# Order of unit 1's first-half key projection against unit 0's attend stage on the tensor engine

A Trainium2 kernel in raw Bass, reviewed for correctness before it was run.

## The reference

~~~python
import numpy as np
import jax
import jax.numpy as jnp
def _softmax(x, axis=-1):
    return jax.nn.softmax(x, axis=axis)
def _gelu(x):
    return jax.nn.gelu(x, approximate=True)
def _silu(x):
    return jax.nn.silu(x)
def _sigmoid(x):
    return jax.nn.sigmoid(x)
def _layernorm(x, axis=-1, eps=1e-05):
    m = jnp.mean(x, axis=axis, keepdims=True)
    v = jnp.var(x, axis=axis, keepdims=True)
    return (x - m) / jnp.sqrt(v + eps)
def _scatter_add(tgt, idx, src, axis=0):
    return tgt.at[idx].add(src)
def _segment_sum(src, seg, n):
    return jax.ops.segment_sum(src, seg, n)
kernel_name = 'mk_cond_seq_d2_seqx_r2_87fb6e'
def setup_inputs(seed: int=0):
    np.random.seed(seed)
    _w = jnp.asarray
    def _rec_inputs():
        import jax
        import jax.numpy as jnp
        _rk = jax.random.key(seed)
        x = 7.22e-05 + 1 * jax.random.normal(jax.random.fold_in(_rk, 1), (8, 512, 512), jnp.float32)
        _lenS = 512 - jax.random.randint(jax.random.fold_in(_rk, 7), (8,), 0, max(1, 512 // 4) + 1, jnp.int32)
        _lenS2 = 512 - jax.random.randint(jax.random.fold_in(_rk, 8), (8,), 0, max(1, 512 // 4) + 1, jnp.int32)
        cond_2048 = 0.00782532 + 1.00527 * jax.random.normal(jax.random.fold_in(_rk, 11), (8, 1024), jnp.float32)
        _validS = jnp.arange(512)[None, :] < _lenS[:, None]
        _validS2 = jnp.arange(512)[None, :] < _lenS2[:, None]
        _causal = jnp.tril(jnp.ones((512, 512), dtype=bool))
        mask_BxSx1_fk1 = jnp.where(jnp.ones((8, 512, 1), dtype=bool), 1.0, 0.0).astype(jnp.float32)
        mask_BxS_ik0 = jnp.where(jnp.broadcast_to(_validS[:, :], (8, 512)), 0, 1).astype(jnp.int32)
        return (x, cond_2048, mask_BxSx1_fk1, mask_BxS_ik0)
    x, cond_2048, mask_BxSx1_fk1, mask_BxS_ik0 = _rec_inputs()
    def _L0_cond_setup():
        import jax, jax.numpy as jnp
        import numpy as np
        B, T, D, H, TE = (4, 1024, 512, 8, 1024)
        EPS = 1e-05
        def _ln(x, w, b):
            m = jnp.mean(x, axis=-1, keepdims=True)
            v = jnp.mean((x - m) ** 2, axis=-1, keepdims=True)
            return (x - m) * jax.lax.rsqrt(v + EPS) * w + b
        key = jax.random.key(seed)
        ks = jax.random.split(key, 16)
        s = 0.02
        inp = {'x': jax.random.normal(ks[0], (B, T, D), jnp.float32), 'emb': jax.random.normal(ks[1], (B, TE), jnp.float32), 'src_mask': (jax.random.uniform(ks[2], (B, T, 1)) > 0.2).astype(jnp.float32), 'num_head': H, 'ln_w': jnp.ones((D,), jnp.float32), 'ln_b': jnp.zeros((D,), jnp.float32), 'Wq': jax.random.normal(ks[3], (D, D), jnp.float32) * s, 'bq': jnp.zeros((D,), jnp.float32), 'Wk': jax.random.normal(ks[4], (D, D), jnp.float32) * s, 'bk': jnp.zeros((D,), jnp.float32), 'Wv': jax.random.normal(ks[5], (D, D), jnp.float32) * s, 'bv': jnp.zeros((D,), jnp.float32), 'W_emb': jax.random.normal(ks[6], (TE, 2 * D), jnp.float32) * s, 'b_emb': jnp.zeros((2 * D,), jnp.float32), 'ln2_w': jnp.ones((D,), jnp.float32), 'ln2_b': jnp.zeros((D,), jnp.float32), 'W_out': jax.random.normal(ks[7], (D, D), jnp.float32) * s, 'b_out': jnp.zeros((D,), jnp.float32)}
        return inp
    _L0_cond_all = _L0_cond_setup()
    _L0_cond_in = {k: v for k, v in _L0_cond_all.items() if k in ('ln_w', 'ln_b', 'Wq', 'bq', 'Wk', 'bk', 'Wv', 'bv', 'W_emb', 'b_emb', 'ln2_w', 'ln2_b', 'W_out', 'b_out')}
    del _L0_cond_all
    def _L1_cond_setup():
        import jax, jax.numpy as jnp
        import numpy as np
        H = 16
        LN_EPS = 1e-05
        def _layernorm(x, scale, bias):
            mu = jnp.mean(x, axis=-1, keepdims=True)
            var = jnp.var(x, axis=-1, keepdims=True)
            return (x - mu) * jax.lax.rsqrt(var + LN_EPS) * scale + bias
        key = jax.random.key(seed)
        ks = jax.random.split(key, 8)
        B, T, D, E = (4, 2048, 512, 1024)
        s = 0.02
        return {'x': jax.random.normal(ks[0], (B, T, D), jnp.float32), 'emb': jax.random.normal(ks[1], (B, E), jnp.float32), 'src_mask': jax.random.randint(ks[2], (B, T), 0, 2).astype(jnp.int32), 'norm_scale': jnp.ones((D,), jnp.float32), 'norm_bias': jnp.zeros((D,), jnp.float32), 'Wq': jax.random.normal(ks[3], (D, D), jnp.float32) * s, 'bq': jnp.zeros((D,), jnp.float32), 'Wk': jax.random.normal(ks[4], (D, D), jnp.float32) * s, 'bk': jnp.zeros((D,), jnp.float32), 'Wv': jax.random.normal(ks[5], (D, D), jnp.float32) * s, 'bv': jnp.zeros((D,), jnp.float32), 'film_emb_W': jax.random.normal(ks[6], (E, 2 * D), jnp.float32) * s, 'film_emb_b': jnp.zeros((2 * D,), jnp.float32), 'film_norm_scale': jnp.ones((D,), jnp.float32), 'film_norm_bias': jnp.zeros((D,), jnp.float32), 'film_out_W': jax.random.normal(ks[7], (D, D), jnp.float32) * s, 'film_out_b': jnp.zeros((D,), jnp.float32)}
    _L1_cond_all = _L1_cond_setup()
    _L1_cond_in = {k: v for k, v in _L1_cond_all.items() if k in ('norm_scale', 'norm_bias', 'Wq', 'bq', 'Wk', 'bk', 'Wv', 'bv', 'film_emb_W', 'film_emb_b', 'film_norm_scale', 'film_norm_bias', 'film_out_W', 'film_out_b')}
    del _L1_cond_all
    return {'x': x, 'cond_2048': cond_2048, 'mask_BxSx1_fk1': mask_BxSx1_fk1, 'mask_BxS_ik0': mask_BxS_ik0, 'L0_cond_ln_w': _L0_cond_in['ln_w'], 'L0_cond_ln_b': _L0_cond_in['ln_b'], 'L0_cond_Wq': _L0_cond_in['Wq'], 'L0_cond_bq': _L0_cond_in['bq'], 'L0_cond_Wk': _L0_cond_in['Wk'], 'L0_cond_bk': _L0_cond_in['bk'], 'L0_cond_Wv': _L0_cond_in['Wv'], 'L0_cond_bv': _L0_cond_in['bv'], 'L0_cond_W_emb': _L0_cond_in['W_emb'], 'L0_cond_b_emb': _L0_cond_in['b_emb'], 'L0_cond_ln2_w': _L0_cond_in['ln2_w'], 'L0_cond_ln2_b': _L0_cond_in['ln2_b'], 'L0_cond_W_out': _L0_cond_in['W_out'], 'L0_cond_b_out': _L0_cond_in['b_out'], 'L1_cond_norm_scale': _L1_cond_in['norm_scale'], 'L1_cond_norm_bias': _L1_cond_in['norm_bias'], 'L1_cond_Wq': _L1_cond_in['Wq'], 'L1_cond_bq': _L1_cond_in['bq'], 'L1_cond_Wk': _L1_cond_in['Wk'], 'L1_cond_bk': _L1_cond_in['bk'], 'L1_cond_Wv': _L1_cond_in['Wv'], 'L1_cond_bv': _L1_cond_in['bv'], 'L1_cond_film_emb_W': _L1_cond_in['film_emb_W'], 'L1_cond_film_emb_b': _L1_cond_in['film_emb_b'], 'L1_cond_film_norm_scale': _L1_cond_in['film_norm_scale'], 'L1_cond_film_norm_bias': _L1_cond_in['film_norm_bias'], 'L1_cond_film_out_W': _L1_cond_in['film_out_W'], 'L1_cond_film_out_b': _L1_cond_in['film_out_b']}
def reference(x, cond_2048, mask_BxSx1_fk1, mask_BxS_ik0, L0_cond_ln_w, L0_cond_ln_b, L0_cond_Wq, L0_cond_bq, L0_cond_Wk, L0_cond_bk, L0_cond_Wv, L0_cond_bv, L0_cond_W_emb, L0_cond_b_emb, L0_cond_ln2_w, L0_cond_ln2_b, L0_cond_W_out, L0_cond_b_out, L1_cond_norm_scale, L1_cond_norm_bias, L1_cond_Wq, L1_cond_bq, L1_cond_Wk, L1_cond_bk, L1_cond_Wv, L1_cond_bv, L1_cond_film_emb_W, L1_cond_film_emb_b, L1_cond_film_norm_scale, L1_cond_film_norm_bias, L1_cond_film_out_W, L1_cond_film_out_b):
    import jax
    import jax.numpy as jnp
    def _L0_cond_ref(x, emb, src_mask, num_head, ln_w, ln_b, Wq, bq, Wk, bk, Wv, bv, W_emb, b_emb, ln2_w, ln2_b, W_out, b_out):
        import jax, jax.numpy as jnp
        import numpy as np
        B, T, D, H, TE = (4, 1024, 512, 8, 1024)
        EPS = 1e-05
        def _ln(x, w, b):
            m = jnp.mean(x, axis=-1, keepdims=True)
            v = jnp.mean((x - m) ** 2, axis=-1, keepdims=True)
            return (x - m) * jax.lax.rsqrt(v + EPS) * w + b
        b, t, d = x.shape
        h = num_head
        dh = d // h
        xn = _ln(x, ln_w, ln_b)
        q = xn @ Wq + bq
        k = xn @ Wk + bk + (1.0 - src_mask) * -1000000.0
        q = jax.nn.softmax(q.reshape(b, t, h, dh), axis=-1)
        k = jax.nn.softmax(k.reshape(b, t, h, dh), axis=1)
        v = ((xn @ Wv + bv) * src_mask).reshape(b, t, h, dh)
        att = jnp.einsum('bnhd,bnhl->bhdl', k, v)
        y = jnp.einsum('bnhd,bhdl->bnhl', q, att).reshape(b, t, d)
        emb_out = (jax.nn.silu(emb) @ W_emb + b_emb)[:, None, :]
        scale, shift = jnp.split(emb_out, 2, axis=2)
        hh = _ln(y, ln2_w, ln2_b) * (1.0 + scale) + shift
        hh = jax.nn.silu(hh) @ W_out + b_out
        return x + hh
    def _L1_cond_ref(x, emb, src_mask, norm_scale, norm_bias, Wq, bq, Wk, bk, Wv, bv, film_emb_W, film_emb_b, film_norm_scale, film_norm_bias, film_out_W, film_out_b):
        import jax, jax.numpy as jnp
        import numpy as np
        H = 16
        LN_EPS = 1e-05
        def _layernorm(x, scale, bias):
            mu = jnp.mean(x, axis=-1, keepdims=True)
            var = jnp.var(x, axis=-1, keepdims=True)
            return (x - mu) * jax.lax.rsqrt(var + LN_EPS) * scale + bias
        B, T, D = x.shape
        dh = D // H
        xn = _layernorm(x, norm_scale, norm_bias)
        q = xn @ Wq + bq
        k = xn @ Wk + bk
        v = xn @ Wv + bv
        mask = (src_mask == 1)[:, :, None]
        k = jnp.where(mask, -jnp.inf, k)
        v = jnp.where(mask, 0.0, v)
        q = q.reshape(B, T, H, dh).transpose(0, 2, 1, 3)
        k = k.reshape(B, T, H, dh).transpose(0, 2, 1, 3)
        v = v.reshape(B, T, H, dh).transpose(0, 2, 1, 3)
        q = jax.nn.softmax(q, axis=-1)
        k = jax.nn.softmax(k, axis=2)
        attn = jnp.einsum('bhse,bhsd->bhed', k, v)
        y = jnp.einsum('bhtd,bhed->bhte', q, attn)
        y = y.transpose(0, 2, 1, 3).reshape(B, T, D)
        emb_out = jax.nn.silu(emb) @ film_emb_W + film_emb_b
        scale, shift = jnp.split(emb_out, 2, axis=-1)
        h = _layernorm(y, film_norm_scale, film_norm_bias) * (1.0 + scale[:, None, :]) + shift[:, None, :]
        h = jax.nn.silu(h) @ film_out_W + film_out_b
        return x + h
    x = _L0_cond_ref(x, cond_2048, mask_BxSx1_fk1, 8, L0_cond_ln_w, L0_cond_ln_b, L0_cond_Wq, L0_cond_bq, L0_cond_Wk, L0_cond_bk, L0_cond_Wv, L0_cond_bv, L0_cond_W_emb, L0_cond_b_emb, L0_cond_ln2_w, L0_cond_ln2_b, L0_cond_W_out, L0_cond_b_out)
    x = _L1_cond_ref(x, cond_2048, mask_BxS_ik0, L1_cond_norm_scale, L1_cond_norm_bias, L1_cond_Wq, L1_cond_bq, L1_cond_Wk, L1_cond_bk, L1_cond_Wv, L1_cond_bv, L1_cond_film_emb_W, L1_cond_film_emb_b, L1_cond_film_norm_scale, L1_cond_film_norm_bias, L1_cond_film_out_W, L1_cond_film_out_b)
    return x
_drawn_inputs = setup_inputs
def setup_inputs(seed=0):
    import zlib
    import numpy as np
    out = dict(_drawn_inputs(seed))
    spreads = {'L0_cond_ln_w': (1.0, 0.6),
     'L0_cond_ln_b': (0.0, 0.1),
     'L0_cond_bq': (0.0, 0.8),
     'L0_cond_bk': (0.0, 2.0),
     'L0_cond_bv': (0.0, 0.1),
     'L0_cond_b_emb': (0.0, 0.1),
     'L0_cond_ln2_w': (1.0, 0.2),
     'L0_cond_ln2_b': (0.0, 0.1),
     'L0_cond_b_out': (0.0, 0.1),
     'L1_cond_norm_scale': (1.0, 0.2),
     'L1_cond_norm_bias': (0.0, 0.1),
     'L1_cond_bq': (0.0, 0.296),
     'L1_cond_bk': (0.0, 2.0),
     'L1_cond_bv': (0.0, 0.1),
     'L1_cond_film_emb_b': (0.0, 0.1),
     'L1_cond_film_norm_scale': (1.0, 0.2),
     'L1_cond_film_norm_bias': (0.0, 0.305),
     'L1_cond_film_out_b': (0.0, 0.1)}
    factors = {'L0_cond_Wq': 8.0, 'L0_cond_Wk': 8.0}
    for name, (base, spread) in spreads.items():
        noise = np.random.default_rng([zlib.crc32(name.encode()), seed]).standard_normal(out[name].shape)
        drawn = base * np.exp(spread * noise) if base else spread * noise
        out[name] = jnp.asarray(drawn.astype(out[name].dtype))
    for name, factor in factors.items():
        out[name] = (out[name] * factor).astype(out[name].dtype)
    return out
~~~

## The kernel before

This version passed the check below.

Parts that the change does not touch are left out, as marked.

~~~python
from contextlib import ExitStack
import concourse.bass as bass
from concourse import mybir
P = 128
LAYERS = 2
B, S, D, E = 8, 512, 512, 1024
T = S // P
C = D // P
KE = E // P
UNITS = LAYERS * B
LAST = UNITS - 1
HEADS = (8, 16)
EPS = 1e-5
RING = 6
HALF = P // 2
UP = 2.0**13
X_UP = 2.0**11
NORM_MAX = float(D) ** 0.5 * 1.001
ONE = 2.0**15
LN_ONE = 10.397207708399179
MASK_ADD = 1e6
MASKED_OUT = -3e38
EXP_BITS = 0x7F800000
TINY = 2.0**-38
# ... lines 25 to 27 left out
ALU = mybir.AluOpType
ACT = mybir.ActivationFunctionType
AX_X = mybir.AxisListType.X
LN_W, LN_B, B_K, LN2_W, LN2_B, B_EMB = 0, 4, 8, 12, 16, 20
COLS = 28
V_BOUND, FILM = 4, 5
XR = 4
K_, V_, Q_, O_ = range(4)
PREPARED = ((K_, Q_, V_, O_), (K_, V_, Q_, O_))
Q_FIRST = (0, LAST)
PREP = 3
def layer_of(u):
    return u // B
def tiles_of(name, unit, which=range(4)):
# ... lines 42 to 54 left out
BANKS = {"K": (0, 1, 2, 3), "first": (4, 5, 0, 1), "second": (2, 3, 4, 5), "O": (2, 3, 0, 1), "Y": (2, 3, 4, 5), "next": (0, 1, 0, 1), "last": (2, 3, 4, 5)}
# ... lines 56 to 65 left out
PLACES = [place for u in range(UNITS + 1) for place in order(u)]
# ... lines 67 to 76 left out
def build(nc, x_d, emb_d, mask0_d, mask1_d, w_d, bias_d, wemb_d, cols_d, ident_d, blocks_d, out_d):
    with ExitStack() as ctx:
        def sb(name, shape, dt):
            return ctx.enter_context(nc.sbuf_tensor("sb_" + name, shape, dt))
        def sem(name):
            return ctx.enter_context(nc.semaphore(name))
        x = sb("x", [P, XR * T, D], F32)
        w_hi0 = [sb(f"w_hi{i}", [P, C, D], F16) for i in range(4)]
        w_lo0 = [sb(f"w_lo{i}", [P, C, D], F16) for i in range(4)]
        w_hi1 = sb("w_hi4", [P, 3, C, D], F16)
        w_lo1 = sb("w_lo4", [P, 3, C, D], F16)
# ... lines 88 to 158 left out
        ring_banks = ctx.enter_context(nc.psum_tensor("ring", [P, RING, 512], F32))
        ring = [ring_banks[:, i, :] for i in range(RING)]
        att_ps = ctx.enter_context(nc.psum_tensor("att_ps", [P, C, P], F32))
        film_ps = ctx.enter_context(nc.psum_tensor("film_ps", [P, 512], F32))
        film_d = nc.dram_tensor("film_rows", (LAYERS, B, 2, D), F32, kind="Internal").ap()
        mask_d = nc.dram_tensor("mask_terms", (LAYERS, B, S), F32, kind="Internal").ap()
        def bank(name, i, unit):
            return ring[bank_of(name, i, unit)]
        def y_at(t):
# ... lines 168 to 185 left out
        htok_f32 = htok[:].rearrange("p n t d -> p (n t d)").bitcast(F32).rearrange("p (t d) -> p t d", t=T)
        xt_hi, xt_lo = xt_parts[:, 0], xt_parts[:, 1]
        ht_hi, ht_lo = ht_parts[:, 0], ht_parts[:, 1]
        ht_f32 = ht_parts[:].rearrange("p n t c m -> p (n t c m)").bitcast(F32).rearrange("p (t d) -> p t d", t=T)
# ... lines 190 to 192 left out
        emb, emb_half, emb_tanh = (flat(att)[:, i * KE * B:(i + 1) * KE * B].rearrange("p (k b) -> p k b", k=KE) for i in range(3))
        film_part = [slice(c * 32, c * 32 + 32) for c in range(C)]
        def v_of(u):
            return {0: ht_f32, LAST: tok_f32.rearrange("p (t d) -> p t d", t=T)}.get(u, v_or_q)
# ... lines 197 to 205 left out
        def xt(u, t):
            return x[:, u % XR * T + t, :]
        w_hi = ([w[:] for w in w_hi0], [w_hi1[:, m] for m in range(3)] + [w_hi0[K_][:]])
        w_lo = ([w[:] for w in w_lo0], [w_lo1[:, m] for m in range(3)] + [w_lo0[K_][:]])
        stages = ((w_stage, v_parts, kt_or_y, w_stage), (w_stage, wemb, w_stage, wemb))
        film_w = [w[:].rearrange("p m c n -> p (m c n)").bitcast(F32).rearrange("p (k n) -> p k n", k=KE - 2) for w in (w_hi1, w_lo1)]
# ... lines 212 to 277 left out
        def freed_by(stage, unit):
            if stage == "V":
                return v_lo_ready if layer_of(unit) else v_biased
            return {"K": k_masked, "Q": q_exp, "O": x_new, "Y": y_scaled}[stage]
        block = ctx.enter_context(nc.Block())
# ... lines 283 to 285 left out
        def _(sp):
            def load_mask(u):
                if u == 1:
                    sp.wait_ge(mask_stored, 32)
                else:
                    sp.wait_ge(k_masked, 4 * (u - 1))
                sp.dma_start(mask_add[:, u % 2, :], mask_d[layer_of(u), u % B:u % B + 1, :].broadcast_to([P, S])).then_inc(mask_loaded, 16)
            def load_w(layer, m):
                if m == O_:
# ... lines 295 to 313 left out
            def load_rows(u):
                layer = layer_of(u)
                sp.wait_ge(film_stored, 64 * (layer + 1))
                sp.dma_start(rows_now[:], film_d[layer, u % B:u % B + 1].broadcast_to([P, 2, D])).then_inc(rows_loaded, 16)
# ... lines 318 to 342 left out
            def turn_x(u, j):
                sp.wait_ge(done["V" if u in Q_FIRST else "Q"], 4 * u + 2 * j + 2)
                for out, source, ready, turned in ((xt_hi, flat_x[0], xp_hi_ready, xt_hi_ready), (xt_lo, flat_x[1], xp_lo_ready, xt_lo_ready)):
                    turn(out[:, 2 * j:2 * j + 2].rearrange("p t c m -> p (t c) m"), source[:, 2 * j * D:2 * (j + 1) * D],
                         ready, 4 * u + 2 * j + 2, turned)
# ... lines 348 to 416 left out
            for unit, tiles, new, count in ((LAST - 1, (0, 1), x_new, 4 * LAST - 2), (LAST - 1, (2, 3), x_added, 2), (LAST, (0,), x_added, 3),
                                            (LAST, (1,), x_added, 4), (LAST, (2,), x_new, 4 * LAST - 1), (LAST, (3,), x_new, 4 * LAST)):
                lo, hi = tiles[0], tiles[-1] + 1
                sp.wait_ge(new, count)
                sp.dma_start(out_d[unit % B, lo * P:hi * P, :].rearrange("(t p) d -> p t d", p=P), xu(unit)[:, lo:hi, :]).then_inc(out_stored, 16)
            sp.wait_ge(out_stored, 16 * (UNITS - 2 + 6))
        @block.tensor
        def _(pe):
            def take_bank(name, i, unit):
                users = previous_users((name, i, unit))
                for stage, n, owner in users:
# ... lines 428 to 432 left out
                elif unit == 0 and name == "Q":
                    pe.wait_ge(shift_folded, folded(0, Q_))
                return bank(name, i, unit)
            def product(out, pairs, at=()):
                for n, (lhs, rhs) in enumerate(pairs):
                    for place, other in at:
                        if n == place:
                            other()
                    last = nc.tensor.matmul(out, lhs, rhs, start=(n == 0), stop=(n == len(pairs) - 1))
                return last
            def split_pairs(lhs_hi, lhs_lo, rhs_hi, rhs_lo):
                return [p for c in range(C) for p in ((lhs_hi(c), rhs_hi(c)), (lhs_hi(c), rhs_lo(c)), (lhs_lo(c), rhs_hi(c)))]
            def first_keys():
                hi, lo = w_hi[0][K_], w_lo[0][K_]
                outs = []
                for i in range(C):
                    outs.append(take_bank("K", i, 0).rearrange("p (t m) -> p t m", t=T))
                    for c in range(C):
                        if i == 0:
                            pe.wait_ge(w_hi_ready, c + 1)
                            pe.wait_ge(x0_hi_ready, T)
                        nc.tensor.matmul(outs[i], hi[:, c, i * P:i * P + P], xt_hi[:, :, c, :], start=(c == 0), stop=False)
                shift_parts(0, Q_)
                pe.wait_ge(x0_lo_ready, T)
                for i in range(C):
                    for c in range(C):
                        nc.tensor.matmul(outs[i], hi[:, c, i * P:i * P + P], xt_lo[:, :, c, :], start=False, stop=False)
                    if i == 1:
                        sum_w(0, Q_)
                for i in range(C):
                    for c in range(C):
                        if i == 0:
                            pe.wait_ge(w_ready[0], c + 1)
                        last = nc.tensor.matmul(outs[i], lo[:, c, i * P:i * P + P], xt_hi[:, :, c, :], start=False, stop=(c == C - 1))
                    last.then_inc(done["K"], 1)
                    if i == 1:
                        shift_sums(0, K_)
                shift_sums(0, Q_)
                shift_parts(0, V_)
                sum_w(0, V_)
            def project_keys(u, tiles=range(C), between=lambda i: None):
                hi, lo = w_hi[layer_of(u)][K_], w_lo[layer_of(u)][K_]
                for i in tiles:
                    f = slice(i * P, i * P + P)
                    out = take_bank("K", i, u).rearrange("p (t m) -> p t m", t=T)
                    product(out, split_pairs(lambda c: hi[:, c, f], lambda c: lo[:, c, f],
                                             lambda c: xt_hi[:, :, c, :], lambda c: xt_lo[:, :, c, :])).then_inc(done["K"], 1)
                    between(i)
            def keys_by_halves(u):
                hi, lo = w_hi[layer_of(u)][K_], w_lo[layer_of(u)][K_]
                if u == 1:
                    pe.wait_ge(first_rows_ready, C)
                outs = [take_bank("K", i, u).rearrange("p (t m) -> p t m", t=T) for i in range(2)]
                pe.wait_ge(xt_hi_ready, 32 * u - 16)
                pe.wait_ge(xt_lo_ready, 32 * u - 16)
                for i in range(2):
                    f = slice(i * P, i * P + P)
                    for c in range(C):
                        for n, (w, xs) in enumerate(((hi, xt_hi), (hi, xt_lo), (lo, xt_hi))):
                            nc.tensor.matmul(outs[i][:, 0:2, :], w[:, c, f], xs[:, 0:2, c, :], start=(c == n == 0), stop=False)
                pe.wait_ge(xt_hi_ready, 32 * u)
                for i in range(2):
                    f = slice(i * P, i * P + P)
                    for c in range(C):
                        for w in (hi, lo):
                            nc.tensor.matmul(outs[i][:, 2:4, :], w[:, c, f], xt_hi[:, 2:4, c, :], start=False, stop=False)
                pe.wait_ge(xt_lo_ready, 32 * u)
                for i in range(2):
                    f = slice(i * P, i * P + P)
                    for c in range(C):
                        last = nc.tensor.matmul(outs[i][:, 2:4, :], hi[:, c, f], xt_lo[:, 2:4, c, :], start=False, stop=(c == C - 1))
                    last.then_inc(done["K"], 1)
            def project_tokens(name, unit, m, a_hi, a_lo, tiles=range(T), between=lambda i: None, at=()):
                hi, lo = w_hi[layer_of(unit)][m], w_lo[layer_of(unit)][m]
                for i in tiles:
                    out = take_bank(name, i, unit)
                    product(out, split_pairs(lambda c: a_hi[:, i, c, :], lambda c: a_lo[:, i, c, :],
                                             lambda c: hi[:, c, :], lambda c: lo[:, c, :]), at).then_inc(done[name], 1)
                    between(i)
            def output(unit, tiles=range(T), between=lambda i: None, at=()):
                project_tokens("O", unit, O_, ht_hi, ht_lo, tiles, between, at)
            def ln2_in_rows():
                pe.wait_ge(cols_loaded, 16)
                for layer in range(LAYERS):
                    for n, at in enumerate((LN2_W, LN2_B)):
                        for c in range(C):
                            column = cols[:, layer, at + c:at + c + 1].broadcast_to([P, 32])
                            out = ring[5][film_part[c], (2 * layer + n) * P:(2 * layer + n) * P + P]
                            last = nc.tensor.matmul(out, column, ident[:], start=True, stop=True)
                last.then_inc(ln2_turned, 1)
            def film_product(layer, half):
                if layer:
                    pe.wait_ge(h_ready, 8)
                else:
                    pe.wait_ge(emb_ready, 1)
                pe.wait_ge(film_w_loaded[layer][half], 32)
                out = film_at(half)
                for c in range(C):
                    at = B_EMB + C * half + c
                    nc.tensor.matmul(out[film_part[c], :], cols[:, layer, at:at + 1].broadcast_to([P, 32]), ident[:], start=True, stop=False)
                for k in range(KE):
                    for c in range(C):
                        last = nc.tensor.matmul(out[film_part[c], :], emb_wide[:, k, :], film_w_at(half, k)[:, c * P:c * P + P],
                                                start=False, stop=(k == KE - 1))
                last.then_inc(film_half, 1)
            def bound_film(layer):
                pe.wait_ge(film_peak, layer + 1)
                nc.tensor.matmul(sum_at(FILM), ones[:], peak[:, layer, FILM:FILM + 1], start=True, stop=True).then_inc(film_bounded, 1)
            def first_rows():
                pe.wait_ge(film_ready, 1)
                pe.wait_ge(q_exp, 4)
                for c in range(C):
                    at = c % 2 * 2 * P
                    last = nc.tensor.matmul(ring[c // 2][:, at:at + 2 * P], ident[:, 32 * c:32 * c + 1].broadcast_to([P, P]),
                                            film[:].rearrange("p n e -> p (n e)"), start=True, stop=True)
                last.then_inc(first_rows_spread, 1)
            def sum_w(layer, m):
# ... lines 550 to 552 left out
                if m == V_:
                    nc.tensor.matmul(sum_at(V_BOUND), ones[:], peak[:, layer, V_BOUND:V_BOUND + 1], start=True, stop=True)
                nc.tensor.matmul(sum_at(m), ones[:], peak[:, layer, m:m + 1], start=True, stop=True).then_inc(w_summed, 1)
            def shift_parts(layer, m):
                if m != K_:
# ... lines 558 to 564 left out
                for c in range(C):
                    if (layer, m) == (0, K_):
                        pe.wait_ge(wk_loaded[c], 16)
                    column = cols[:, layer, LN_B + c:LN_B + c + 1].broadcast_to([P, 32])
                    last = nc.tensor.matmul(out[c * 32:c * 32 + 32, :], column, stages[layer][m][:, c, :], start=True, stop=True)
                last.then_inc(shift_part, 1)
            def shift_sums(layer, m):
                pe.wait_ge(shift_copied, folded(layer, m))
                out, rows = shift_at(layer, m), shift_rows(layer, m)
                if (layer, m) in ((0, K_), (1, K_), (1, V_)):
                    for c in range(C):
                        last = nc.tensor.matmul(out[:, c:c + 1], rows[:, c * P:c * P + P], ones[:, 0:1], start=True, stop=True)
                else:
                    last = nc.tensor.matmul(out, ones[:], rows, start=True, stop=True)
                last.then_inc(shift_summed, 1)
            def pairs_of_heads(c, pairs):
                for n, (lhs, rhs) in enumerate(pairs):
                    for j in range(2):
                        g = slice(j * HALF, j * HALF + HALF)
                        last = nc.tensor.matmul(att_ps[g, c, g], lhs[:, g], rhs[:, g], start=(n == 0), stop=(n == len(pairs) - 1))
                return last
            def attention(u):
# ... lines 587 to 591 left out
                for c in range(C):
                    f = slice(c * P, c * P + P)
                    k_parts = (lambda t: tile(kt_hi, c, t), lambda t: tile(kt_lo, c, t))
                    v_parts_t = (lambda t: v_hi[:, t, f], lambda t: v_lo[:, t, f])
                    left, right = (k_parts, v_parts_t) if layer_of(u) == 0 else (v_parts_t, k_parts)
                    last = pairs_of_heads(c, split_pairs(*left, *right))
                last.then_inc(att_summed, 1)
            def first_attention():
                pe.wait_ge(kt_hi_ready, 16)
                pe.wait_ge(kt_lo_ready, 16)
                for tiles in (range(T - 1), (T - 1,)):
                    pe.wait_ge(v_lo_ready, tiles[-1] + 1)
                    for c in range(C):
                        f = slice(c * P, c * P + P)
                        for t in tiles:
                            pairs = ((tile(kt_hi, c, t), v_hi[:, t, f]), (tile(kt_hi, c, t), v_lo[:, t, f]), (tile(kt_lo, c, t), v_hi[:, t, f]))
                            for n, (lhs, rhs) in enumerate(pairs):
                                for j in range(2):
                                    g = slice(j * HALF, j * HALF + HALF)
                                    last = nc.tensor.matmul(att_ps[g, c, g], lhs[:, g], rhs[:, g], start=(c == t == n == 0),
                                                            stop=(c == C - 1 and t == T - 1 and n == 2))
                last.then_inc(att_summed, 1)
            def attend(u):
                pe.wait_ge(qt_hi_ready, 16 * (u + 1))
                if u not in Q_FIRST:
                    pe.wait_ge(att_lo_ready, att_count(u))
                for pair in ((0, 1), (2, 3)):
                    take_bank("Y", pair[0], u)
                    for t in pair:
                        for c in range(C):
                            if u in Q_FIRST and t == 0:
                                pe.wait_ge(att_lo_ready, (att_count(u - 1) if u else 0) + c + 1)
                            for n, part in enumerate((att_hi, att_lo)):
                                for j in range(2):
                                    g = slice(j * HALF, j * HALF + HALF)
                                    nc.tensor.matmul(y_at(t)[:, j, c * HALF:c * HALF + HALF], tile(qt_hi, t, c)[g, :], part[g, c, g],
                                                     start=(t % 2 == c == n == 0), stop=False)
                    if pair[0] == 0:
                        pe.wait_ge(qt_lo_ready, 16 * (u + 1))
                    for t in pair:
                        for c in range(C):
                            for j in range(2):
                                g = slice(j * HALF, j * HALF + HALF)
                                last = nc.tensor.matmul(y_at(t)[:, j, c * HALF:c * HALF + HALF], tile(qt_lo, t, c)[g, :], att_hi[g, c, g],
                                                        start=False, stop=(t == pair[1] and c == C - 1))
                        last.then_inc(done["Y"], 1)
            def first_unit():
                def with_q(i):
                    if i % 2 == 0:
                        film_product(0, i // 2)
                    elif i == 1:
                        shift_sums(0, V_)
                first_keys()
                pe.wait_ge(q0_ready, 1)
                project_tokens("Q", 0, Q_, xt_hi, xt_lo, between=with_q)
                pe.wait_ge(w_ready[0], 8)
                project_tokens("V", 0, V_, xt_hi, xt_lo, (0, 1, 2))
                project_tokens("V", 0, V_, xt_hi, xt_lo, (3,), at=((4, lambda: bound_film(0)),))
                first_rows()
                first_attention()
                attend(0)
                sum_w(0, O_)
            def step(u):
                shifted = PREPARED[1][u - PREP] if PREP <= u < PREP + 3 else None
                def with_q(i):
                    if u == 2 and i < 2:
                        film_product(1, i)
                    if shifted is not None and i == 0:
                        pe.wait_ge(h_ready, 4 * u)
                        shift_parts(1, shifted)
                    elif shifted is not None and i == 2:
                        shift_sums(1, shifted)
                def with_o(i):
                    if u == 2 and i == 3:
                        bound_film(1)
                    if PREP <= u < PREP + 4 and i == 3:
                        sum_w(1, PREPARED[1][u - PREP])
                if u == B:
                    pe.wait_ge(w_ready[1], 1)
                keys_by_halves(u)
                project_keys(u, (2, 3))
                if u == B:
                    pe.wait_ge(w_ready[1], 2)
                project_tokens("V", u, V_, xt_hi, xt_lo)
                if u == B:
                    pe.wait_ge(w_ready[1], 3)
                project_tokens("Q", u, Q_, xt_hi, xt_lo, between=with_q)
                if shifted is not None:
                    pe.wait_ge(shift_folded, folded(1, shifted))
                pe.wait_ge(h_ready, 4 * u)
                attention(u)
                if u == 1:
                    pe.wait_ge(o0_ready, 1)
                if u == B + 1:
                    pe.wait_ge(w_ready[1], 4)
                pe.wait_ge(ht_hi_ready, 16 * u)
                pe.wait_ge(ht_lo_ready, 16 * u)
                output(u - 1, between=with_o)
                attend(u)
            def last_unit(u):
                keys_by_halves(u)
                project_keys(u, (2, 3))
                project_tokens("Q", u, Q_, xt_hi, xt_lo)
                project_tokens("V", u, V_, xt_hi, xt_lo)
                pe.wait_ge(ht_hi_ready, 16 * u)
                pe.wait_ge(ht_lo_ready, 16 * u)
# ... lines 698 to 704 left out
            def turn_h(t):
# ... lines 706 to 712 left out
                for c in range(C):
                    last = nc.tensor.transpose(out[:, c * P:c * P + P], kt_or_y[:, t, c * P:c * P + P], ident[:])
                last.then_inc(h_turned, 1)
            def last_output(t, at=()):
# ... lines 717 to 720 left out
            pe.wait_ge(mask_rows_loaded, 16)
            nc.tensor.transpose(att_ps[:, 0, 0:B * T], mask_rows[0], ident[0:B * T, 0:B * T]).then_inc(mask_turned, 1)
            for t in range(T):
                if t == 2:
# ... lines 725 to 729 left out
                for c in range(C):
                    turned = nc.tensor.transpose(ring[t][:, c * P:c * P + P], k_or_qt[:, t, c * P:c * P + P], ident[:])
                turned.then_inc(x0_turned, 1)
            shift_parts(0, K_)
# ... lines 734 to 743 left out
        def _(dve):
# ... lines 745 to 752 left out
            def power(layer, n, end=None, step=1):
                at = (slice(None), layer, slice(n, n + 1 if end is None else end, step))
                link(nc.vector.tensor_scalar(scale_down[at].bitcast(I32), peak_all[at].bitcast(I32), EXP_BITS, None, ALU.bitwise_and))
                link(nc.vector.tensor_scalar(scale_up[at].bitcast(I32), scale_down[at].bitcast(I32), EXP_BITS, None, ALU.bitwise_xor))
# ... lines 757 to 837 left out
            def first_x_low(t):
                dve.wait_ge(x0_hi_ready, t + 1)
                nc.vector.tensor_tensor(xt_lo[:, t], ring[t].rearrange("p (c m) -> p c m", c=C), xt_hi[:, t], ALU.subtract
                                        ).then_inc(x0_lo_ready, 1)
            def split_low(m):
                for c in range(C):
                    dve.wait_ge(w_hi_ready, 4 * prepared(0, m) - C + c + 1)
                    nc.vector.scalar_tensor_tensor(out=w_lo[0][m][:, c, :], in0=stages[0][m][:, c, :], scalar=ln_up[:, 0, m, c:c + 1],
                                                   in1=w_hi[0][m][:, c, :], op0=ALU.mult, op1=ALU.subtract).then_inc(w_ready[0], 1)
            def rows_of_film(layer):
                dve.wait_ge(film_half, 2 * layer + 2)
# ... lines 849 to 872 left out
            def x_statistics(pair):
                lo, hi = 2 * pair, 2 * pair + 2
                for t in range(lo, hi):
                    dve.wait_ge(x0_loaded[t], 16)
                    nc.vector.bn_stats(x_stats[:, t, :], xt(0, t)).then_inc(x_stats_ready, 1)
                wait_here(x_stats_ready, hi, 4)
                for t in range(lo, hi):
                    nc.vector.bn_aggr(x_mean_var[:, t, :], x_stats[:, t, :]).then_inc(x_mv_ready, 1)
                dve.wait_ge(x_mv_ready, hi)
                nc.vector.tensor_scalar(x_var[:, lo:hi], x_mean_var[:, lo:hi, 1], EPS, X_UP**-2, ALU.add, ALU.mult).then_inc(x_var_ready, 1)
            def x_affine(pair):
                lo, hi = 2 * pair, 2 * pair + 2
                dve.wait_ge(x_rstd_ready, pair + 1)
                nc.vector.scalar_tensor_tensor(out=x_add[:, lo:hi], in0=x_mean_var[:, lo:hi, 0], scalar=-1.0, in1=x_rstd[:, lo:hi],
                                               op0=ALU.mult, op1=ALU.mult).then_inc(x_affine_ready, 1)
            def masked_keys(u, i):
# ... lines 889 to 892 left out
                wait_here(done["K"], 4 * u + i + 1, i)
                nc.vector.tensor_tensor_reduce(k_or_qt[:, i, :], bank("K", i, u), mask_add[:, u % 2, :], scale_down[:, layer_of(u), K_:K_ + 1],
                                               -3.4e38, ALU.add, ALU.max, k_max[:, i:i + 1]).then_inc(k_masked, 1)
            def key_shift(u):
                bias_k = cols[:, layer_of(u), B_K:B_K + C]
                dve.wait_ge(k_masked, 4 * (u + 1))
                nc.vector.tensor_tensor(k_top[:], k_max[:], bias_k, ALU.add).then_inc(k_top_ready, 1)
# ... lines 900 to 913 left out
            def values(u, t):
                layer = layer_of(u)
                dve.wait_ge(done["V"], 4 * u + t + 1)
                down = scale_down[:, layer, V_:V_ + 1]
                if layer:
                    dve.wait_ge(v_hi_ready, 4 * u + t + 1)
                    nc.vector.scalar_tensor_tensor(out=v_lo[:, t, :], in0=bank("V", t, u), scalar=down, in1=v_hi[:, t, :],
                                                   op0=ALU.mult, op1=ALU.subtract).then_inc(v_lo_ready, 1)
                else:
                    if u:
                        dve.wait_ge(xp_lo_ready, 4 * (u + 1))
                    nc.vector.scalar_tensor_tensor(out=v_of(u)[:, t, :], in0=bank("V", t, u), scalar=down, in1=bias_v[:],
                                                   op0=ALU.mult, op1=ALU.add).then_inc(v_biased, 1)
            def by_head(a, u):
                return a.rearrange("p (h e) -> p h e", h=HEADS[layer_of(u)])
            def wide(a, u):
                heads = HEADS[layer_of(u)]
                return a[:, 0:heads].unsqueeze(2).broadcast_to([P, heads, D // heads])
            def queries(u, t):
                layer, heads = layer_of(u), HEADS[layer_of(u)]
                here = bank("Q", t, u)
                dve.wait_ge(done["Q"], 4 * u + t + 1)
                nc.vector.scalar_tensor_tensor(out=here, in0=here, scalar=scale_down[:, layer, Q_:Q_ + 1],
# ... lines 937 to 941 left out
            def mask_attention(u):
                layer = layer_of(u)
                dve.wait_ge(att_summed, u + 1)
                if u == 0:
# ... lines 946 to 957 left out
            def query_sums(u, tiles=range(T)):
                layer, heads = layer_of(u), HEADS[layer_of(u)]
                for t in tiles:
                    dve.wait_ge(q_exp, 4 * u + t + 1)
                    nc.vector.tensor_reduce(q_sum[:, t, 0:heads], by_head(q[:, t, :], u), AX_X, ALU.add).then_inc(q_summed, 1)
            def query_recip(u):
                layer, heads = layer_of(u), HEADS[layer_of(u)]
                dve.wait_ge(q_summed, 4 * (u + 1))
                nc.vector.tensor_scalar(q_sum[:, :, 0:heads], q_sum[:, :, 0:heads], y_up[:, layer:layer + 1], None, ALU.mult
# ... lines 967 to 973 left out
            def residual(unit, t):
                layer = layer_of(unit)
                dve.wait_ge(x_biased, 4 * (unit + 1))
                dve.wait_ge(done["O"], 4 * unit + t + 1)
                nc.vector.scalar_tensor_tensor(out=xt(unit, t), in0=bank("O", t, unit), scalar=down_o[:, layer:layer + 1],
                                               in1=xt(unit, t), op0=ALU.mult, op1=ALU.add).then_inc(x_new, 1)
            def attended(u, t):
                half = HEADS[layer_of(u)] // 2
                here = y_at(t).rearrange("p j (s e) -> p j s e", s=half)
                recip = q_recip[:, t, 0:2 * half].rearrange("p (j s) -> p j s", j=2).unsqueeze(3).broadcast_to([P, 2, half, C * HALF // half])
# ... lines 984 to 988 left out
            def y_moments(u, tiles):
                lo, hi = tiles[0], tiles[-1] + 1
                wait_here(y_stats_ready, 4 * u + hi, 5)
                for t in tiles:
                    nc.vector.bn_aggr(y_mean_var[:, t, :], y_stats[:, t, :]).then_inc(y_mv_ready, 1)
                dve.wait_ge(y_mv_ready, 4 * u + hi)
                nc.vector.tensor_scalar(y_var[:, lo:hi], y_mean_var[:, lo:hi, 1], EPS, None, ALU.add).then_inc(y_var_ready, 1)
            def centre(unit, t):
                if unit:
# ... lines 998 to 1174 left out
        def _(act):
            def scale_of(layer, m, c):
                return scale_up[:, layer, m:m + 1] if m == O_ else ln_up[:, layer, m, c:c + 1]
            def split_high(m):
                act.wait_ge(w_scale_ready, prepared(0, m))
                for c in range(C):
                    nc.scalar.activation(w_hi[0][m][:, c, :], stages[0][m][:, c, :], ACT.Copy, scale=scale_of(0, m, c)).then_inc(w_hi_ready, 1)
            def scale_and_split(layer, m):
                act.wait_ge(w_scale_ready, prepared(layer, m))
# ... lines 1184 to 1194 left out
            def high_weight(layer, m, n, c):
                act.wait_ge(w_scaled, n + c + 1)
                nc.scalar.copy(w_hi[layer][m][:, c, :], stages[layer][m][:, c, :]).then_inc(w_hi_ready, 1)
            def copy_shift(layer, m):
                act.wait_ge(shift_part, folded(layer, m))
# ... lines 1200 to 1252 left out
            def tanh_of(unit, t):
                layer = layer_of(unit)
                act.wait_ge(z_ready, 4 * unit + t + 1)
                if t >= 2:
# ... lines 1257 to 1277 left out
            def high_values(u, tiles):
                layer = layer_of(u)
                if u > 1:
                    act.wait_ge(x_squared, 4 * min(u + 1, LAST))
# ... lines 1282 to 1284 left out
                for t in tiles:
                    if u == LAST and t < 2:
                        act.wait_ge(done["V"], 4 * u + t + 1)
                        nc.scalar.activation(v_of(u)[:, t, :], bank("V", t, u), ACT.Copy, scale=scale_down[:, layer, V_:V_ + 1]
                                             ).then_inc(v_full, 1)
                        act.wait_ge(v_full, t + 1)
                        nc.scalar.copy(v_hi[:, t, :], v_of(u)[:, t, :]).then_inc(v_hi_ready, 1)
                    elif layer:
                        act.wait_ge(done["V"], 4 * u + t + 1)
                        nc.scalar.activation(v_hi[:, t, :], bank("V", t, u), ACT.Copy, scale=scale_down[:, layer, V_:V_ + 1]
                                             ).then_inc(v_hi_ready, 1)
                    else:
# ... lines 1297 to 1301 left out
            def exponent_of_queries(u, t):
                act.wait_ge(q_centred, 4 * u + t + 1)
                if layer_of(u):
                    act.wait_ge(xp_lo_ready, 4 * min(u + 1, LAST))
                elif u:
                    act.wait_ge(v_lo_ready, 4 * u + t + 1)
                nc.scalar.activation(q[:, t, :], bank("Q", t, u), ACT.Exp, bias=ln_one[:]).then_inc(q_exp, 1)
            def halve_queries(u, t):
                if t == 0:
# ... lines 1311 to 1406 left out
            def scale_output(unit, t, n):
                act.wait_ge(done["O"], 4 * unit + t + 1)
                if n == 0:
                    act.wait_ge(q_summed, 4 * UNITS)
                    act.wait_ge(q_lo_ready, 4 * UNITS)
                layer = layer_of(unit)
                nc.scalar.activation(v_or_q[:, n, :], bank("O", t, unit), ACT.Copy, scale=down_o[:, layer:layer + 1]).then_inc(o_scaled, 1)
            def last_high_h(t):
                act.wait_ge(h_turned, t + 1)
# ... lines 1416 to 1424 left out
            for pair in range(2):
# ... lines 1426 to 1429 left out
                for t in range(2 * pair, 2 * pair + 2):
                    act.wait_ge(x0_turned, t + 1)
                    nc.scalar.copy(xt_hi[:, t], ring[t].rearrange("p (c m) -> p c m", c=C)).then_inc(x0_hi_ready, 1)
            act.wait_ge(ln2_turned, 1)
            nc.scalar.copy(ln2_rows[:].rearrange("p l n e -> p (l n e)"), ring[5]).then_inc(ln2_ready, 1)
# ... lines 1435 to 1598 left out
_W = (("L0_cond_Wk", "L0_cond_Wv", "L0_cond_Wq", "L0_cond_W_out"),
      ("L1_cond_Wk", "L1_cond_Wv", "L1_cond_Wq", "L1_cond_film_out_W"))
_ROWS = (("L0_cond_bv", "L0_cond_bq", "L0_cond_b_out"),
         ("L1_cond_bv", "L1_cond_bq", "L1_cond_film_out_b"))
_WEMB = ("L0_cond_W_emb", "L1_cond_film_emb_W")
_COLS = (("L0_cond_ln_w", "L0_cond_ln_b", "L0_cond_bk", "L0_cond_ln2_w", "L0_cond_ln2_b", "L0_cond_b_emb"),
         ("L1_cond_norm_scale", "L1_cond_norm_bias", "L1_cond_bk", "L1_cond_film_norm_scale",
          "L1_cond_film_norm_bias", "L1_cond_film_emb_b"))
def kernel(**inputs):
# ... lines 1608 to 1628 left out
    ap = {k[3:]: nc.dram_tensor(k, v.shape, mybir.dt.from_np(v.dtype), kind="ExternalInput").ap() for k, v in arrays.items()}
    out = nc.dram_tensor("out_0", (B, S, D), F32, kind="ExternalOutput").ap()
# ... lines 1631 to 1636 left out
~~~

## The change

The first-half key matmuls, which cover token tiles 0 and 1 of feature tiles 0 and 1, become a function of their own, `keys_of_first_half(u, i)`. For unit 1 they are issued between `first_attention()` and `attend(0)`, so that the tensor engine has work while the transposed queries and the split attention matrix of unit 0 are prepared. `keys_by_halves(1)` later adds the second half onto the same two open PSUM banks. All later units keep the old order.

~~~diff
--- before.py
+++ after.py
@@ -477,20 +477,25 @@
                     out = take_bank("K", i, u).rearrange("p (t m) -> p t m", t=T)
                     product(out, split_pairs(lambda c: hi[:, c, f], lambda c: lo[:, c, f],
                                              lambda c: xt_hi[:, :, c, :], lambda c: xt_lo[:, :, c, :])).then_inc(done["K"], 1)
                     between(i)
-            def keys_by_halves(u):
+            def keys_of_first_half(u, i):
                 hi, lo = w_hi[layer_of(u)][K_], w_lo[layer_of(u)][K_]
                 if u == 1:
                     pe.wait_ge(first_rows_ready, C)
-                outs = [take_bank("K", i, u).rearrange("p (t m) -> p t m", t=T) for i in range(2)]
+                out = take_bank("K", i, u).rearrange("p (t m) -> p t m", t=T)
                 pe.wait_ge(xt_hi_ready, 32 * u - 16)
                 pe.wait_ge(xt_lo_ready, 32 * u - 16)
-                for i in range(2):
-                    f = slice(i * P, i * P + P)
-                    for c in range(C):
-                        for n, (w, xs) in enumerate(((hi, xt_hi), (hi, xt_lo), (lo, xt_hi))):
-                            nc.tensor.matmul(outs[i][:, 0:2, :], w[:, c, f], xs[:, 0:2, c, :], start=(c == n == 0), stop=False)
+                f = slice(i * P, i * P + P)
+                for c in range(C):
+                    for n, (w, xs) in enumerate(((hi, xt_hi), (hi, xt_lo), (lo, xt_hi))):
+                        nc.tensor.matmul(out[:, 0:2, :], w[:, c, f], xs[:, 0:2, c, :], start=(c == n == 0), stop=False)
+            def keys_by_halves(u):
+                hi, lo = w_hi[layer_of(u)][K_], w_lo[layer_of(u)][K_]
+                outs = [bank("K", i, u).rearrange("p (t m) -> p t m", t=T) for i in range(2)]
+                if u > 1:
+                    keys_of_first_half(u, 0)
+                    keys_of_first_half(u, 1)
                 pe.wait_ge(xt_hi_ready, 32 * u)
                 for i in range(2):
                     f = slice(i * P, i * P + P)
                     for c in range(C):
@@ -648,8 +653,10 @@
                 project_tokens("V", 0, V_, xt_hi, xt_lo, (0, 1, 2))
                 project_tokens("V", 0, V_, xt_hi, xt_lo, (3,), at=((4, lambda: bound_film(0)),))
                 first_rows()
                 first_attention()
+                keys_of_first_half(1, 0)
+                keys_of_first_half(1, 1)
                 attend(0)
                 sum_w(0, O_)
             def step(u):
                 shifted = PREPARED[1][u - PREP] if PREP <= u < PREP + 3 else None
~~~

## The check

The check is the build for the chip, then a run in the instruction-level simulator with its race detector on. The run must end, and the outputs must be finite and agree with the reference within bounds. The ways it can end:

A. it passes
B. a data race: two accesses to the same memory (SBUF, PSUM or DRAM) that nothing orders, a PSUM bank conflict among them
C. a semaphore race: a wait that different increments can meet, or an increment or clear that is not ordered with a wait and can change what the wait sees
D. deadlock or hang: instructions wait on each other for ever, whether the build finds the cycle, the simulator stops, or the run times out
E. NaN or inf turns up in an output or on the way
F. wrong values: finite, but they differ from the reference by more than the check allows
G. a read of memory that was never written or still holds another tile's data, or an access out of bounds
H. the build refuses the kernel: no space, an operand or instruction that the hardware rules do not allow, or a check of the builder such as low-precision accumulation
I. the chip stops the program with an error

## The review, before the run

**New PE order.** It is now `first_rows`, `first_attention`, K(1,0) and K(1,1) first halves, `attend(0)`, `sum_w(0, O_)`, then the second halves in `step(1)`. The matmul set, operands and flags are unchanged. The order for u = 1 and the time of its waits move.

**Banks 0 and 1, earlier users.** With unit 0 query-first, Q uses "first": (4, 5, 0, 1), so Q(0,2) and Q(0,3) were the last projections there. `take_bank` waits for `q_exp`, and `first_rows` has already waited for `q_exp` 4. `first_rows` then writes `ring[c // 2]`, which is banks 0 and 1. Its readers are covered by `pe.wait_ge(first_rows_ready, C)`, which moved with the code and stands before the first matmul. Safe.

**Open groups across `attend(0)`.** On trn2 a start flag clears written-bits over a whole bank in the quadrants it touches (the Trainium skill, "PSUM — Partial Sum Buffer"). A start in bank 0 or 1 between the halves would therefore clear the written-bits of the groups left open there.
- `attend(0)` uses "Y": (2, 3, 4, 5), so it is disjoint.
- `sum_w(0, O_)` writes `sum_at(O_)`, whose definition is not shown. `first_keys` calls `sum_w(0, Q_)` while K groups in banks 0 to 3 are open, and `sum_at` is indexed only by number, so it very probably lies outside those banks.
- The second half uses `start=False` on columns 2:4, whose bits were cleared by the first half's start, so it overwrites and then accumulates as before.

**Bank bookkeeping.** `keys_by_halves` now uses `bank` instead of `take_bank`. For u > 1, `keys_of_first_half(u, 0)` and `(u, 1)` take both banks just before. For u = 1 they were taken in `first_unit`. Each runs exactly once per unit, the last unit included. `done["K"]` still rises only in the second half, so `masked_keys` cannot read early, and the count stays at 4 per unit.

**Operands.** The waits are `xt_hi_ready` and `xt_lo_ready` >= 32 - 16 = 16. `turn_x(0, 0)` supplies 16 each after `done["V"]` >= 2, and V(0) is already issued on PE. The read covers `xs[:, 0:2]`, while `turn_x(0, 1)` writes tiles 2:4. The next overwrite, `turn_x(1, 0)`, waits for Q of unit 1, which is later in PE order. `w_hi[0][K_]` and `w_lo[0][K_]` were finished for unit 0. The wait values match those used in every later unit, so no new semaphore pattern appears.

**Deadlock.** This is the real risk. PE now needs three things before it issues `attend(0)` or `sum_w(0, O_)`: `first_rows_ready` = 4, `xt_hi_ready` = 16 and `xt_lo_ready` = 16. A cycle closes if the engine that copies the first rows, or that makes `xp_hi` or `xp_lo` for tiles 0 and 1 of unit 1, first waits for `done["Y"]` or for the layer 0 `O_` weight sum. Placing the first-row copies after `attended(0, t)` would have been legal in the old order.

The program orders of DVE, ACT and SP are in omitted lines, so this cannot be closed completely. Three things speak against a cycle:
- The old K(1) needed the same values straight after `attend(0)`, so making them late would have stalled PE.
- In later layer 0 units `values` waits for `xp_lo_ready` 4(u+1), so the next unit's x parts precede Y there. Unit 0 omits that wait, so this is only indirect evidence.
- The film rows are spread before `first_attention`, so their copy fits naturally in the gap before Y.

SP's transposes of x and q for unit 0 may be in either order. Neither visibly depends on Y.

**Numerics.** Accumulation order within each K bank is identical, and no dtype or shape changed.

**Least trust:** `pe.wait_ge(first_rows_ready, C)` now standing ahead of `attend(0)`.

Chances: A 66, B 4, C 2, D 22, E 1, F 3, G 1, H 1, I 0.

Forecast: A

## The result

The version failed with a semaphore race.

~~~text
SemaphoreRace: PE (I-1244) waits for semaphore $208 xt_hi_ready >= 16, which can be met by SP (I-91) (incremented it to 16) and also by SP (I-106) (incremented it to 32): on hardware the wait may pass after either.
~~~

## The repair

A later version passed the same check. Against the failing version:

~~~diff
--- before.py
+++ after.py
@@ -336,18 +336,21 @@
                 turn(ht_hi.rearrange("p t c m -> p (t c) m"), flat_h[0], h_hi_ready, 4 * u, ht_hi_ready)
                 turn(ht_lo.rearrange("p t c m -> p (t c) m"), flat_h[1], h_lo_ready, 4 * u, ht_lo_ready)
             def turn_k(u):
                 if u == 0:
                     sp.wait_ge(q0_ready, 1)
                 turn(blocks_of(kt_hi), kq_hi[:], k_hi_ready, 4 * (u + 1), kt_hi_ready)
                 turn(blocks_of(kt_lo), k_lo, k_lo_ready, 4 * (u + 1), kt_lo_ready)
             def turn_x(u, j):
                 sp.wait_ge(done["V" if u in Q_FIRST else "Q"], 4 * u + 2 * j + 2)
+                if (u, j) == (0, 1):
+                    sp.wait_ge(xt_hi_ready, 16)
+                    sp.wait_ge(xt_lo_ready, 16)
                 for out, source, ready, turned in ((xt_hi, flat_x[0], xp_hi_ready, xt_hi_ready), (xt_lo, flat_x[1], xp_lo_ready, xt_lo_ready)):
                     turn(out[:, 2 * j:2 * j + 2].rearrange("p t c m -> p (t c) m"), source[:, 2 * j * D:2 * (j + 1) * D],
                          ready, 4 * u + 2 * j + 2, turned)
             def turn_q(u):
                 sp.wait_ge(kt_hi_ready, 16 * (u + 1))
                 sp.wait_ge(kt_lo_ready, 16 * (u + 1))
                 turn(blocks_of(qt_hi), kq_hi[:], q_hi_ready, 4 * (u + 1), qt_hi_ready)
                 turn(blocks_of(qt_lo), q_lo, q_lo_ready, 4 * (u + 1), qt_lo_ready)
             def first_step():
@@ -488,19 +491,19 @@
                 f = slice(i * P, i * P + P)
                 for c in range(C):
                     for n, (w, xs) in enumerate(((hi, xt_hi), (hi, xt_lo), (lo, xt_hi))):
                         nc.tensor.matmul(out[:, 0:2, :], w[:, c, f], xs[:, 0:2, c, :], start=(c == n == 0), stop=False)
             def keys_by_halves(u):
                 hi, lo = w_hi[layer_of(u)][K_], w_lo[layer_of(u)][K_]
                 outs = [bank("K", i, u).rearrange("p (t m) -> p t m", t=T) for i in range(2)]
                 if u > 1:
                     keys_of_first_half(u, 0)
-                    keys_of_first_half(u, 1)
+                keys_of_first_half(u, 1)
                 pe.wait_ge(xt_hi_ready, 32 * u)
                 for i in range(2):
                     f = slice(i * P, i * P + P)
                     for c in range(C):
                         for w in (hi, lo):
                             nc.tensor.matmul(outs[i][:, 2:4, :], w[:, c, f], xt_hi[:, 2:4, c, :], start=False, stop=False)
                 pe.wait_ge(xt_lo_ready, 32 * u)
                 for i in range(2):
                     f = slice(i * P, i * P + P)
@@ -649,19 +652,18 @@
                 first_keys()
                 pe.wait_ge(q0_ready, 1)
                 project_tokens("Q", 0, Q_, xt_hi, xt_lo, between=with_q)
                 pe.wait_ge(w_ready[0], 8)
                 project_tokens("V", 0, V_, xt_hi, xt_lo, (0, 1, 2))
                 project_tokens("V", 0, V_, xt_hi, xt_lo, (3,), at=((4, lambda: bound_film(0)),))
                 first_rows()
                 first_attention()
                 keys_of_first_half(1, 0)
-                keys_of_first_half(1, 1)
                 attend(0)
                 sum_w(0, O_)
             def step(u):
                 shifted = PREPARED[1][u - PREP] if PREP <= u < PREP + 3 else None
                 def with_q(i):
                     if u == 2 and i < 2:
                         film_product(1, i)
                     if shifted is not None and i == 0:
                         pe.wait_ge(h_ready, 4 * u)
~~~

## Which parts matter

Each of these was run through the same check:

- only the part of the repair at lines 345 to 345 (from `for out, source, ready, turned in ((xt_hi, flat_x[0], xp_hi_ready, xt_`) of the failing version: passed the check
- only the part of the repair at lines 497 to 497 (from `keys_of_first_half(u, 1)`) of the failing version: failed with a semaphore race, as before
- only the part of the repair at lines 658 to 658 (from `keys_of_first_half(1, 1)`) of the failing version: failed with a semaphore race, as before

## Why

**The wait.** `keys_of_first_half(1, 0)` contains `pe.wait_ge(xt_hi_ready, 32 * u - 16)`. For u = 1 that is `xt_hi_ready >= 16`, the wait in the tool message.

**The two increments.** The increments come from SP in `turn_x`. By the counts, I-91 is the `xt_hi` part of `turn_x(0, 0)`, which brings the semaphore to 16. I-106 is the `xt_hi` part of `turn_x(0, 1)`, which brings it to 32. PE needs only the first.

**Why nothing orders them.** The gate of `turn_x` is `sp.wait_ge(done["V" if u in Q_FIRST else "Q"], 4 * u + 2 * j + 2)`. For u = 0 it asks for `done["V"]` >= 2 at j = 0 and >= 4 at j = 1. The call also passes `4 * u + 2 * j + 2` as the count for `xp_hi_ready`, so 2 and then 4.

PE issues all four V products of unit 0 before `first_rows()`. Both gates can therefore be open before PE reaches its wait. No visible line makes the second transfer wait for the first to land, or for PE to have passed. Both can be in flight on one semaphore, and a count of 16 need not mean that the first is complete.

By contrast, `turn_x(1, 0)` needs `done["Q"]` >= 6. PE produces that in `step(1)`, after its wait for 32, so that increment cannot interfere.

**What the change removed.** The same wait with the same value passed in the earlier version. There it came after `attend(0)`, which waits for `qt_hi_ready` and `qt_lo_ready` >= 16, among others, and after `sum_w(0, O_)`, whose first lines are left out. Moving the first half ahead of `attend(0)` took those waits out from in front of it. In later units the first half still follows `attend(u - 1)`, and the version with only the SP waits added passed with those units left as they are.

**What the repair does.** The part inside `turn_x` decides:

`if (u, j) == (0, 1):`
`sp.wait_ge(xt_hi_ready, 16)`
`sp.wait_ge(xt_lo_ready, 16)`

With it alone the version passed. SP now issues the second pair only after the first pair has fully counted. Any value of at least 16 that PE sees then implies that tiles 0 and 1 have landed, even if it already reads 32. This is a cure, not a silencing of the check, because it orders the two transfers. PE's wait is left as it was.

The other two parts together move `keys_of_first_half(1, 1)` back into `step(1)`; alone, the one at line 497 issues it twice and the one at line 658 leaves it out. Each alone failed with the same kind of race. Neither touches `turn_x`, and `keys_of_first_half(1, 0)` still waits ahead of `attend(0)`. Nothing in them orders the two increments. Their effect as a pair without the SP waits is not run.

**What stays open.**
- The message names only `xt_hi_ready`. The `xt_lo_ready` wait has the same form and the same `done["V"]` gates, so it most likely had the same race. A repair with only the `xt_hi_ready` wait is not run.
- Which wait inside `attend(0)`, or in the omitted lines of `sum_w`, gave the old order its safety, and by which chain through SP, cannot be told. SP's call order and the body of `turn` are left out.

## On a chip

The hazard is very likely real there: the Trainium skill, "DMA: Bandwidth & Descriptors", says that a DMA runs on up to 16 engines that finish independently and each add to its count of 16, and that of two DMAs sharing a semaphore the later one's early counts can satisfy the wait for the earlier one, which was seen as stale data on trn2. Here PE could multiply partly stale `xt_hi` data for tiles 0 and 1 and give finite wrong keys with no error. That `turn` issues such a DMA is inferred from SP's steps of 16, and no chip run is shown.

## The review in hindsight

The fault was missed, and C was given 2 of 100. The step that went wrong is: "The wait values match those used in every later unit, so no new semaphore pattern appears." It assumed that an unchanged value at a new place in the program keeps its meaning. It did not ask what separated the wait for 16 from the increment to 32.

The review had the pieces. It noted that `turn_x(0, 0)` supplies 16 and that `turn_x(0, 1)` writes tiles 2:4, but it treated the latter only as a question of overlapping data.

The printed body of `turn_x` would have shown the hazard. Its gate for j = 1 is `done["V"]` >= 4, which PE supplies before `first_rows()`, and no line there waits for `xt_hi_ready`. SP's call order is left out, so a certain verdict was not available, but C deserved far more weight.

The deadlock worry, at 22, proved empty. The version with only the SP waits added keeps both early first halves and passed.

## What to carry to other kernels

When a wait moves earlier in an engine's program, list every increment of its semaphore that can now be outstanding at that point, not only the one that supplies the value. If a later increment's gate can already be open, and neither its issuer nor the waiting engine has already waited for something that shows the first transfer landed, an intermediate value does not say which transfer has landed. Two ways to remove that doubt are to make the issuer wait for the first transfer's full count before it starts the second, as the passing repair does, and to give each transfer in flight its own semaphore; the other orderings of the data still have to be checked. A matching wait value in other trips proves nothing when the waits in front of it differ.
